# A change to a kernel

A Trainium2 kernel in raw Bass. Each change is traced through the code before it is run; then its result is given, and at the end why.

## The inputs

The reference program's inputs, by name, type and shape:

~~~text
x: float32 [64, 128, 128]
ctx_512: float32 [64, 120, 64]
L0_xattn_Wq: float32 [128, 128]
L0_xattn_Wkv: float32 [256, 64]
L0_xattn_Wo: float32 [128, 128]
L0_ffn_Wr: float32 [8, 128]
L0_ffn_br: float32 [8]
L0_ffn_W1: float32 [8, 512, 128]
L0_ffn_b1: float32 [8, 512]
L0_ffn_W2: float32 [8, 128, 512]
L0_ffn_b2: float32 [8, 128]
L1_xattn_ln1_g: float32 [128]
L1_xattn_ln1_b: float32 [128]
L1_xattn_ln2_g: float32 [128]
L1_xattn_ln2_b: float32 [128]
L1_xattn_a1_wq: float32 [16, 128, 32]
L1_xattn_a1_wk: float32 [16, 128, 32]
L1_xattn_a1_wv: float32 [16, 128, 32]
L1_xattn_a1_li1_w: float32 [512, 128]
L1_xattn_a1_li1_b: float32 [128]
L1_xattn_a1_lnx_g: float32 [128]
L1_xattn_a1_lnx_b: float32 [128]
L1_xattn_a1_lny_g: float32 [128]
L1_xattn_a1_lny_b: float32 [128]
L1_xattn_a1_ln3_g: float32 [128]
L1_xattn_a1_ln3_b: float32 [128]
L1_xattn_a1_li2_w: float32 [128, 512]
L1_xattn_a1_li2_b: float32 [512]
L1_xattn_a1_li3_w: float32 [512, 128]
L1_xattn_a1_li3_b: float32 [128]
L1_xattn_a2_wq: float32 [16, 128, 32]
L1_xattn_a2_wk: float32 [16, 64, 32]
L1_xattn_a2_wv: float32 [16, 64, 32]
L1_xattn_a2_li1_w: float32 [512, 128]
L1_xattn_a2_li1_b: float32 [128]
L1_xattn_a2_lnx_g: float32 [128]
L1_xattn_a2_lnx_b: float32 [128]
L1_xattn_a2_lny_g: float32 [64]
L1_xattn_a2_lny_b: float32 [64]
L1_xattn_a2_ln3_g: float32 [128]
L1_xattn_a2_ln3_b: float32 [128]
L1_xattn_a2_li2_w: float32 [128, 512]
L1_xattn_a2_li2_b: float32 [512]
L1_xattn_a2_li3_w: float32 [512, 128]
L1_xattn_a2_li3_b: float32 [128]
L1_ffn_router_w: float32 [128, 64]
L1_ffn_w1: float32 [64, 128, 128]
L1_ffn_w2: float32 [64, 64, 128]
~~~

## The kernel

This version passes the check below. Parts that the changes do not touch are left out, as marked.

~~~python
import concourse.bass as bass
from concourse import mybir
from contextlib import ExitStack
F32 = mybir.dt.float32
BF16 = mybir.dt.bfloat16
I32 = mybir.dt.int32
U32 = mybir.dt.uint32
ALU = mybir.AluOpType
ACT = mybir.ActivationFunctionType
AX = mybir.AxisListType
P = 128
TOK = 128
CTX = 120
LAT = 64
HEADS = 16
NG = 4
D0 = 8
D1 = 32
E0, FF0 = 8, 512
E1, TOPK, CAP, I1 = 64, 4, 128, 64
EPS = 1e-5
def positive(n):
    return not isinstance(n, int) or n > 0
class Unit:
    def __init__(self, base, i, per, r):
        self.base, self.i, self.per, self.r = base, i, per, r
# ... lines 27 to 30 left out
def build_program(nc, t, out, NB=64):
    NTOK = NB * TOK
    TILES0 = NB + E0
    PAD0 = NTOK
    SLOTS0 = E0 * NTOK + TILES0 * P
    SLOTS1 = E1 * CAP
    CROWS = TOPK * NTOK
# ... lines 38 to 41 left out
    list1_d = nc.dram_tensor("list1_d", (SLOTS1, 2), F32).ap()
    c_d = nc.dram_tensor("c_d", (CROWS, P), F32).ap()
    y127_d = nc.dram_tensor("y127_d", (E1, P), F32).ap()
    ctx = ExitStack()
    with ctx:
        def sb(name, shape, dt=F32):
            return ctx.enter_context(nc.sbuf_tensor(name, shape, dt))
        def sem(name):
            return ctx.enter_context(nc.semaphore(name))
        xres = sb("xres", [P, NB, P])
# ... lines 52 to 57 left out
        w1_1 = big[:, 0:8192].rearrange("p (e f) -> p e f", e=E1)
        w2_1 = big[:, 8192:12288].rearrange("p (e h) -> p e h", e=E1 // 2)
# ... lines 60 to 73 stand in the diff
        ltri = sb("ltri", [P, P], BF16)
        onesb = sb("onesb", [P, P], BF16)
        zeros = sb("zeros", [P, P])
        wqT0 = sb("wqT0", [P, P])
        wkvT0 = sb("wkvT0", [LAT, 2 * P])
        woT0 = sb("woT0", [P, P])
        wrT0 = sb("wrT0", [P, E0])
        br0 = sb("br0", [P, E0])
        rw1 = sb("rw1", [P, E1])
        wq, wk, wv, li1, li2, li3, bv = ([sb(f"{n}{a}", [P, 512]) for a in (1, 2)]
                                         for n in ("wq", "wk", "wv", "li1", "li2", "li3", "bv"))
        bq, bk, b2c = ([sb(f"{n}{a}", [P, 4]) for a in (1, 2)] for n in ("bq", "bk", "b2c"))
        li1b, li3b, g_ln, b_ln = ([sb(f"{n}{a}", [P, P]) for a in (1, 2)]
                                  for n in ("li1b", "li3b", "g_ln", "b_ln"))
        cols = sb("cols", [P, 2, 6])
        qT = sb("qT", [P, 2, 512])
        kT = sb("kT", [P, 512])
        kbd = sb("kbd", [P, NG, 512])
        vS = sb("vS", [P, 2, 512])
        nmax = sb("nmax", [P, 2, 4])
        prob = sb("prob", [P, 2, 512])
        pT = sb("pT", [P, 2, 512])
        pTm = sb("pTm", [P, 2, 512])
        den = sb("den", [P, 2, HEADS])
        rd = sb("rd", [P, HEADS])
        rdx = sb("rdx", [P, 512])
        rS = sb("rS", [P, 512])
        oT = sb("oT", [P, 2, 512])
        zS = sb("zS", [P, P])
        zT = sb("zT", [P, P])
# ... lines 104 to 107 left out
        xx = sb("xx", [P, P])
        shared = sb("shared", [P, 1024])
        xxb = shared[:, 0:512].rearrange("p (u d) -> p u d", d=P)
        hT = shared[:, 512:1024]
# ... lines 112 to 119 stand in the diff
        xnS = sb("xnS", [P, 2, P])
        xnT = sb("xnT", [P, P])
        st_h, st_x, st_c, st_3, st_n = (sb(n, [P, 10]) for n in
                                        ("st_h", "st_x", "st_c", "st_3", "st_n"))
        lg = sb("lg", [P, E1])
# ... lines 125 to 137 left out
        count1 = sb("count1", [P, E1])
        pos = sb("pos", [P, E1])
# ... lines 140 to 142 left out
        dest = sb("dest", [P, 2, 4], U32)
        pay = sb("pay", [P, 2, TOPK, 2])
# ... lines 145 to 160 left out
        nt_f = sb("nt_f", [1, E0])
        ends = sb("ends", [1, E0])
# ... lines 163 to 168 stand in the diff
        cb = [vS[:, 0, :], vS[:, 1, :], oT[:, 0, :], oT[:, 1, :]]
        poS = pT[:, 0, :].rearrange("p (b d) -> p b d", d=P)
        poT = pT[:, 1, :].rearrange("p (b d) -> p b d", d=P)
        csum2 = prob
# ... lines 173 to 179 stand in the diff
        s_const = sem("s_const")
# ... lines 181 to 184 left out
        s_made = sem("s_made")
        s_init = sem("s_init")
        s_c0 = sem("s_c0")
        s_prep = sem("s_prep")
        s_prep_pe = sem("s_prep_pe")
        s_q, s_k, s_v = sem("s_q"), sem("s_k"), sem("s_v")
        s_kd = [sem(f"s_kd{g}") for g in range(NG)]
# ... lines 192 to 195 left out
        s_pt = [sem("s_pt_even"), sem("s_pt_odd")]
        s_ptm = sem("s_ptm")
        s_pv = sem("s_pv")
        s_rd = sem("s_rd")
# ... lines 200 to 205 stand in the diff
        s_z, s_c = sem("s_z"), sem("s_c")
        s_ht = sem("s_ht")
        s_zT = sem("s_zT")
        s_qps, s_kps, s_vps = sem("s_qps"), sem("s_kps"), sem("s_vps")
# ... lines 210 to 213 left out
        s_xo = sem("s_xo")
        s_3var, s_3rstd = sem("s_3var"), sem("s_3rstd")
        s_z3, s_z3t, s_z3T = sem("s_z3"), sem("s_z3t"), sem("s_z3T")
        s_li2, s_gelu, s_li3 = sem("s_li2"), sem("s_gelu"), sem("s_li3")
        s_ss = sem("s_ss")
        s_sum = sem("s_sum")
        s_nvar, s_nrstd = sem("s_nvar"), sem("s_nrstd")
        s_xn, s_xnt, s_xnT = sem("s_xn"), sem("s_xnt"), sem("s_xnT")
        s_lgps = sem("s_lgps")
        s_lg = sem("s_lg")
        s_v8 = sem("s_v8")
# ... lines 225 to 228 left out
        s_cumr = sem("s_cumr")
        s_dest = sem("s_dest")
        s_xnd = [sem("s_xnd_even"), sem("s_xnd_odd")]
        s_sc = [sem("s_sc_even"), sem("s_sc_odd")]
        s_sc1 = [sem("s_sc1_even"), sem("s_sc1_odd")]
# ... lines 234 to 254 left out
        NINIT = -(-(SLOTS0 // P) // P) + 2
# ... lines 256 to 263 left out
            def n(self, each, k=0):
                return self.i * (self.per * each) + ((self.base + self.off) * each + k)
            def l(self, each, k=0):
                return self.i * (self.per * each) + (self.off * each + k)
            def b(self, each, k=0):
                return self.i * (2 * each) + (self.first * each + k)
            def gb(self, each, k=0):
                return self.i * (2 * each) + ((self.base + self.first) * each + k)
            def pair(self, each):
                return self.i * each + self.first // 2 * each
# ... lines 274 to 286 left out
        def pipeline_b(eng, half):
# ... lines 288 to 291 left out
            def fixed(p):
                def at(d):
                    q = p + d
                    if 2 <= q < 2 * NB - 2:
                        return seq(0, q + 2)
                    ends = {-2: (0, 0, 0), 0: (1, 1, 0), 2 * NB - 1: (2 * NB - 2, NB - 2, 1),
                            2 * NB + 1: (2 * NB - 1, NB - 1, 1)}
                    return Work(0, 4, *ends[q], NB) if q in ends else None
                return at
            for p in range(-6, 10):
                half(fixed(p))
# ... lines 303 to 309 stand in the diff
            for i in range(2):
# ... lines 311 to 325 left out
        def _(sp):
            x_v = t["x"].rearrange("b s d -> s b d")
# ... lines 328 to 333 stand in the diff
                              (rw1, "router")):
                sp.dma_start(dst[:, :], t[name]).then_inc(s_load0, 16)
            sp.dma_start(br0[:, :], t["br0"].partition_broadcast(P)).then_inc(s_load0, 16)
            def load_rest():
                sp.dma_start(xres[:, FIRST:NB, :], x_v[:, FIRST:NB, :]).then_inc(s_x[1], 16)
                sp.dma_start(ctx_sb[:, FIRST:NB, :], c_v[:, FIRST:NB, :]).then_inc(s_x[1], 16)
            def load_layer1():
                for a in range(2):
                    for n, dst in (("wq", wq), ("wk", wk), ("wv", wv), ("li1", li1), ("li2", li2),
                                   ("li3", li3), ("b2c", b2c)):
                        rows = LAT if (a == 1 and n in ("wk", "wv")) else P
                        sp.dma_start(dst[a][0:rows, :], t[f"{n}{a}"]).then_inc(s_load, 16)
                    for n, dst in (("li1b", li1b), ("li3b", li3b), ("g_ln", g_ln), ("b_ln", b_ln)):
                        sp.dma_start(dst[a][:, :], t[f"{n}{a}"].partition_broadcast(P)).then_inc(s_load, 16)
                    for k, n in enumerate(("lnxg", "lnxb", "lnyg", "lnyb", "ln3g", "ln3b")):
# ... lines 349 to 355 stand in the diff
                for at in range(0, rows, P):
                    n = min(P, rows - at)
                    sp.dma_start(list0_rows[at:at + n, :], padlist0[0:n, :]).then_inc(s_init, 16)
                list1_v = list1_d.rearrange("(p e) c -> p (e c)", e=E1)
                sp.dma_start(list1_v, padlist1[:, :].bitcast(F32)).then_inc(s_init, 16)
                sp.dma_start(xn0_d[NTOK:NTOK + P, :], zeros[:, :]).then_inc(s_init, 16)
# ... lines 362 to 411 left out
            def half_b(at):
                y, t3 = at(4), at(-3)
                if y and y.a == 0:
                    if positive(n := y.b(1, -1)):
                        sp.wait_ge(s_x2, n)
# ... lines 417 to 424 stand in the diff
            for s in range(2):
                sp.wait_ge(s_sc1[s], 64 * (NB // 2))
# ... lines 427 to 465 left out
        def _(pe):
# ... lines 467 to 483 left out
            def scores_ahead(u, h, g):
                if g < 2 and u:
                    scores(u, g + 2)
                if g >= 2 and h:
                    scores(h, g - 2)
            def transposes(u, g):
                T = u.T
                pe.wait_ge(s_exp, u.n(4, g + 1))
                if positive(n := u.n(2, g // 2)):
                    pe.wait_ge(s_pt[g % 2], n)
                for c in range(4):
                    last = tr(tbank[g % 2][0:T, c * P:(c + 1) * P],
                              prob[:, g % 2, c * T:(c + 1) * T], ident)
                last.then_inc(s_tr, 1)
# ... lines 498 to 519 left out
            def spread(u):
                pe.wait_ge(s_rd, u.n(1, 1))
                if positive(n := u.n(1, 0)):
                    pe.wait_ge(s_rs, n)
                for g in range(1 if u.base == 0 else 4):
                    w = slice(g * P, (g + 1) * P)
                    last = tr(dbank[:, w], rdx[:, w], ident)
                last.then_inc(s_r, 1)
            def router_transpose(v, b):
                pe.wait_ge(s_xn, v.gb(1, 1))
                tr(b[:, 0:P], xnS[:, v.bs, :], ident).then_inc(s_xnt, 1)
            def router_logits(v, b, w, n):
                pe.wait_ge(s_xnT, v.gb(1, 1))
                mm(b[:, 0:n], xnT[:, :], w[:, :], start=True, stop=True).then_inc(s_lgps, 1)
            def router_counts(v, b, n):
                pe.wait_ge(s_mask, v.gb(1, 1))
# ... lines 536 to 542 stand in the diff
                if h.base == 0:
                    pe.wait_ge(s_c, h.n(1, 1))
                elif h.a:
                    pe.wait_ge(s_c, h.gb(1, 1))
# ... lines 547 to 666 left out
            def project(h, b, w, x, T, done):
                for c in range(4):
# ... lines 669 to 751 stand in the diff
                pe.wait_ge(s_h, u.count(1, 1))
                pe.wait_ge(s_hT, u.count(1, -1))
                pe.nop(nofuse=True)
                tr(bank[4 + q][:, 0:P], glu[:, q, :], ident).then_inc(s_htr, 1)
# ... lines 756 to 804 left out
        def _(act):
# ... lines 806 to 816 left out
            def exps_ahead(u, h, g):
                if g < 2 and u:
                    exps(u, g + 2)
                if g >= 2 and h:
                    exps(h, g - 2)
            def pt_even(u, g):
                act.wait_ge(s_tr, u.n(4, g + 1))
                if positive(n := u.n(4, g - 1)):
                    act.wait_ge(s_pv, n)
                af(pT[0:u.T, 0, :], tbank[0][0:u.T, :], ACT.Copy).then_inc(s_pt[0], 1)
            def copy_spread(t, width):
                act.wait_ge(s_r, t.n(1, 1))
                if positive(n := t.n(1, 0)):
                    act.wait_ge(s_oT, n)
                af(rS[:, 0:width], dbank[:, 0:width], ACT.Copy).then_inc(s_rs, 1)
            def inputs_T(h):
                act.wait_ge(s_ht, h.n(1, 1))
                if h.base == 0 or h.a:
                    af(cT[:, :], m0[0:LAT, P:P + CTX], ACT.Copy)
                af(zT[:, :], m0[:, 0:P], ACT.Copy).then_inc(s_zT, 1)
            def copy_xnT(v, b):
                act.wait_ge(s_xnt, v.gb(1, 1))
                af(xnT[:, :], b[:, 0:P], ACT.Copy).then_inc(s_xnT, 1)
# ... lines 840 to 862 left out
            def relu(u, q):
                act.wait_ge(s_htr, u.count(1, 1))
                if positive(n := u.count(1, -1)):
                    act.wait_ge(s_yps, n)
# ... lines 867 to 908 stand in the diff
                act.wait_ge(s_h, u.count(1, -1))
                af(silu[:, q, 0:I1], bank[2 + q][:, 0:I1], ACT.Silu).then_inc(s_sil, 1)
            def last_slot(u, k, q):
                act.wait_ge(s_y, u.count(1, 1))
                af(ylast[96:128, k, :], bank[6 + q][96:128, 0:P], ACT.Copy).then_inc(s_yl, 1)
# ... lines 914 to 942 left out
        def _(pool):
            g_ = nc.gpsimd
            def rstd(st, rows=P, a=1.0, c=EPS):
                g_.tensor_scalar(st[0:rows, 8:9], st[0:rows, 7:8], a, c, ALU.mult, ALU.add)
                pool.drain()
                return g_.tensor_tensor(st[0:rows, 9:10], st[0:rows, 8:9], neghalf[0:rows, :], ALU.pow)
# ... lines 949 to 955 stand in the diff
                    pool.wait_ge(s_hvar, h2.n(1, 1))
                    pool.nop(nofuse=True)
                    rstd(st_h).then_inc(s_hrstd, 1)
                if t:
                    pool.wait_ge(s_nvar, t.n(1, 1))
# ... lines 961 to 980 left out
            def scatter(u, k, dst, idx):
                pool.wait_ge(s_y, u.count(1, 1))
                pool.nop(nofuse=True)
                g_.indirect_dma_start(out=dst, out_offset=bass.IndirectOffsetOnAxis(
                    ap=idx[:, k:k + 1].bitcast(U32), axis=0), in_=yS[:, k, :], in_offset=None,
                    bounds_check=dst.shape[0] - 1, oob_is_err=False)\
                    .then_inc(s_ysc[k], 16)
            def experts(n, base, src, dst, idx, ready):
# ... lines 989 to 994 left out
                def after(last):
                    for k in range(RING - LAG, RING):
                        scatter(Unit(base, last, RING, k), k, dst, idx)
# ... lines 998 to 1018 stand in the diff
                    if h2.a:
# ... lines 1020 to 1022 left out
                    if h2.a:
# ... lines 1024 to 1046 stand in the diff
                    rstd(st_x)
                    pool.drain()
                    pool.wait_ge(s_ht, h2.n(1, 0))
                    pool.nop(nofuse=True)
                    normalise(zS[:, :], xx[:, :], st_x).then_inc(s_z, 1)
                    if positive(n := h2.l(1, -3)):
                        pool.wait_ge(s_xo, n)
# ... lines 1054 to 1074 stand in the diff
            pool.wait_ge(s_c0, 16 * (CROWS // (4 * P)))
            def indices_there(u, k):
# ... lines 1077 to 1094 left out
        def _(dve):
            v_ = nc.vector
            def after():
                dve.drain()
            def copy(o, i):
                return v_.tensor_copy(o, i)
            def norm_stats(st, src, done, rows=P):
                v_.bn_stats(st[0:rows, 0:6], src)
                after()
                v_.bn_aggr(st[0:rows, 6:8], st[0:rows, 0:6]).then_inc(done, 1)
            def normalise(dst, src, st, rows=P):
                return v_.tensor_scalar(dst, src, st[0:rows, 6:7], st[0:rows, 9:10],
                                        ALU.subtract, ALU.mult)
# ... lines 1108 to 1115 left out
            def maxima_ahead(u, h, g):
                if g < 2 and u:
                    maxima(u, g + 2)
                if g >= 2 and h:
                    maxima(h, g - 2)
            def pt_odd(u, g):
                dve.wait_ge(s_tr, u.n(4, g + 1))
                if positive(n := u.n(4, g - 1)):
                    dve.wait_ge(s_pv, n)
                copy(pT[0:u.T, 1, :], tbank[1][0:u.T, :]).then_inc(s_pt[1], 1)
# ... lines 1126 to 1139 left out
            def finish_core(u, width):
                dve.wait_ge(s_rs, u.n(1, 1))
                dve.wait_ge(s_pv, u.n(4, 4))
                v_.tensor_tensor(oT[:, u.slot, 0:width], obank[:, 0:width], rS[:, 0:width],
                                 ALU.mult).then_inc(s_oT, 1)
            def bcast(col, n):
                return col.unsqueeze(2).to_broadcast([P, 4, n])
            v_.memset(zeros[:, :], 0.0).then_inc(s_made, 1)
            v_.memset(onesb[:, :], 1.0)
            v_.memset(count0[:, :], 0.0)
# ... lines 1150 to 1157 stand in the diff
            v_.tensor_scalar(wqT0[:, :], wqT0[:, :], float(D0) ** -0.5, None, ALU.mult)\
                .then_inc(s_made, 1)
            dve.wait_ge(s_x[0], 32)
            def project_a(h):
                s = h.slot
                dve.wait_ge(s_qps, h.n(1, 1))
# ... lines 1164 to 1262 left out
            v_.tensor_scalar(stile[:, :], etile[:, :], float(NTOK), None, ALU.mult)
            after()
# ... lines 1265 to 1270 stand in the diff
                if a:
                    after()
                copy(tmp[0:rk, :], cols[0:rk, a, 3:4].to_broadcast([rk, P])).then_inc(s_prep, 1)
# ... lines 1274 to 1340 left out
            def second_norm(h):
# ... lines 1342 to 1350 left out
                after()
                norm_stats(st_x, xx[:, :], s_xvar)
# ... lines 1353 to 1372 stand in the diff
                dve.nop(nofuse=True)
                v_.max(out=v8[:, :], in_=lg[:, :])
                after()
                v_.tensor_scalar(nv0[:, :], v8[:, 0:1], -1.0, None, ALU.mult).then_inc(s_v8, 1)
# ... lines 1377 to 1382 left out
                after()
                v_.tensor_reduce(mask_f[:, :], oh4[:, :, :].rearrange("p k e -> p e k"), AX.X, ALU.add)
# ... lines 1385 to 1402 stand in the diff
                v_.tensor_tensor(oh4s[:, :, :], oh4[:, :, :],
                                 posw[:, :].unsqueeze(1).to_broadcast([P, TOPK, E1]), ALU.mult)
# ... lines 1405 to 1408 left out
                v_.tensor_scalar(pay_i[:, s, :, 0], pay_i[:, s, :, 0], 2.0 * P, None, ALU.add)
# ... lines 1410 to 1458 stand in the diff
                    if positive(n := t.l(1, 0)):
                        dve.wait_ge(s_ss, n)
                    v_.tensor_tensor(xo[:, :], m0[:, 0:P], xxb[:, t.ring, :], ALU.add)\
# ... lines 1462 to 1478 stand in the diff
            after()
# ... lines 1480 to 1537 left out
                step_c(0, k)
# ... lines 1539 to 1560 stand in the diff
    for s in range(2):
# ... lines 1562 to 1565 left out
def layouts(np, a):
    c = np.ascontiguousarray
# ... lines 1568 to 1573 stand in the diff
    o["wrT0"] = c(a["L0_ffn_Wr"].T)
# ... lines 1575 to 1605 left out
    NB = a["x"].shape[0]
# ... lines 1607 to 1613 left out
~~~

## The check

Each version is built for the chip and then run in the instruction-level simulator with its race detector on. The run must end, and the outputs must be finite and agree with the reference within bounds. A version can fail by a data race, a semaphore race, a deadlock, NaN or inf, wrong values, a read of memory that it has not written, or a refusal by the build. The simulator fills memory that was never written with NaN and refuses most reads of bytes that still belong to an earlier tile. The race detector takes semaphore waits and drains, with what follows from them, as order. Queue order serves between TensorE's matmuls and transposes, except in the row-tile case below; on another engine it does not order a compute instruction's write after an earlier compute instruction's read, whatever the distance. It also counts as data races, when nothing orders them, two engines on one PSUM bank and 32-partition quadrant, reads included; two matmuls from different row tiles of one tiling mode into one bank and quadrant; and two Pool instructions in which different Q7 cores both read or both write the same 16 partitions, the cores being counted from each operand's start partition. A wait on an engine's compute instruction covers its earlier compute instructions. Most reads of SBUF or PSUM bytes last written under another tensor's name are refused, padding included.

## Change 1, to the kernel above

~~~diff
--- before.py
+++ after.py
@@ -60,14 +60,13 @@
         cst = sb("cst", [P, CST_WIDTH])
         cst_i = sb("cst_i", [P, CSTI_WIDTH], I32)
         ident = cst[:, 0:128]
-        ltri_f = cst[:, 128:256]
-        ones_h = cst[:, 256:384].rearrange("p (g c) -> p g c", g=NG)
-        ones32 = cst[:, 384:416]
-        iota64 = cst[:, 416:480]
-        slot0 = cst[:, 480:488]
-        kmask = cst[:, 488:492]
-        neghalf = cst[:, 493:494]
-        tilenum = cst[0:1, 494:494 + TILES0]
+        ones32 = cst[:, 128:160]
+        iota64 = cst[:, 160:224]
+        slot0 = cst[:, 224:232]
+        kmask = cst[:, 232:236]
+        neghalf = cst[:, 236:237]
+        tilenum = cst[0:1, 238:238 + TILES0]
+        pick = cst[:, 318:830].rearrange("p (c t) -> p c t", c=4)
         padlist0 = cst_i[:, 0:128]
         padlist1 = cst_i[:, 128:256]
         tokid = cst_i[:, 256:258]
@@ -112,8 +111,8 @@
         b2bc0 = shared[:, :].rearrange("p (e d) -> p e d", e=E0)
         xo = sb("xo", [P, P])
         ss = sb("ss", [P, P])
-        ssa = sb("ssa", [P, P])
-        ssb = sb("ssb", [P, P])
+        ssa = woT0
+        ssb = zeros
         xp = sb("xp", [P, 2, P])
         z3 = sb("z3", [P, P])
         z3T = sb("z3T", [P, P])
@@ -163,6 +162,12 @@
         etile, stile, btile = (rS[0:1, at:at + TILES0] for at in (0, P, 2 * P))
         etile_i = sb("etile_i", [1, TILES0], I32)
         base_i = sb("base_i", [1, TILES0], I32)
+        kT2 = pTm
+        pTb = kbd
+        pTmb = (prob, pT)
+        nm = padlist0.bitcast(F32)
+        nmT = padlist1.bitcast(F32)
+        lnden = rdx
         list1 = kbd[:, 0, 0:2 * (E1 + 4)].rearrange("p (e c) -> p e c", c=2)
         list1_i = list1.bitcast(I32)
         y127 = kbd[0:E1, 1, 0:P]
@@ -173,7 +178,9 @@
         acc = pTm[:, 0, :].rearrange("p (b d) -> p b d", d=P)
         acc2 = pTm[:, 1, :].rearrange("p (b d) -> p b d", d=P)
         outS = kT[:, :].rearrange("p (b d) -> p b d", d=P)
-        bank = [ctx.enter_context(nc.psum_tensor(f"bank{i}", [P, 512], F32)) for i in range(8)]
+        core = ctx.enter_context(nc.psum_tensor("core", [P, 4, 512], F32))
+        bank = [core[:, i, :] for i in range(4)]
+        bank += [ctx.enter_context(nc.psum_tensor(f"bank{i}", [P, 512], F32)) for i in range(4, 8)]
         sbank, tbank = bank[0:2], bank[2:4]
         obank, dbank = bank[4], bank[5]
         m0, m1 = bank[6], bank[7]
@@ -200,6 +207,10 @@
         s_r = sem("s_r")
         s_rs = sem("s_rs")
         s_oT = sem("s_oT")
+        s_score, s_nm, s_nmt, s_nmT = sem("s_score"), sem("s_nm"), sem("s_nmt"), sem("s_nmT")
+        s_scoreT, s_pexp, s_pmask = sem("s_scoreT"), sem("s_pexp"), sem("s_pmask")
+        s_den, s_ln, s_rden = sem("s_den"), sem("s_ln"), sem("s_rden")
+        s_val, s_oTb = sem("s_val"), sem("s_oTb")
         s_hvar, s_hrstd = sem("s_hvar"), sem("s_hrstd")
         s_xvar, s_xrstd = sem("s_xvar"), sem("s_xrstd")
         s_cvar, s_crstd = sem("s_cvar"), sem("s_crstd")
@@ -303,7 +314,7 @@
             with eng.Fori(3, NPAIR - 1) as i:
                 for r in range(4):
                     half(lambda d: seq(i, r + d))
-            for p in range(2 * NB - 6, 2 * NB + 7):
+            for p in range(2 * NB - 6, 2 * NB + 8):
                 half(fixed(p))
         def ring_rounds(eng, n, step, after):
             rounds = n // RING
@@ -328,6 +339,7 @@
             c_v = t["ctx"].rearrange("b s d -> s b d")
             sp.dma_start(cst[:, :], t["cst"]).then_inc(s_const, 16)
             sp.dma_start(cst_i[:, :], t["cst_i"]).then_inc(s_const, 16)
+            sp.dma_start(xx[:, :], t["ltri"]).then_inc(s_const, 16)
             sp.dma_start(xres[:, 0:FIRST, :], x_v[:, 0:FIRST, :]).then_inc(s_x[0], 16)
             sp.dma_start(ctx_sb[:, 0:FIRST, :], c_v[:, 0:FIRST, :]).then_inc(s_x[0], 16)
             for dst, name in ((wqT0, "wqT0"), (wkvT0, "wkvT0"), (woT0, "woT0"), (wrT0, "wrT0"),
@@ -349,7 +361,7 @@
                         rows = LAT if (a == 1 and n.startswith("lny")) else P
                         sp.dma_start(cols[0:rows, a, k:k + 1], t[f"{n}{a}"]).then_inc(s_load, 16)
             def start_lists():
-                sp.wait_ge(s_const, 32)
+                sp.wait_ge(s_const, 48)
                 sp.wait_ge(s_made, 2)
                 rows = SLOTS0 // P
                 list0_rows = list0_d.rearrange("(r q) o -> r (q o)", q=P)
@@ -417,8 +429,6 @@
                         sp.nop(nofuse=True)
                     sp.dma_start(yb[:, y.bs, :], y0_d[bass.ds(y.batch * P, P), :])\
                         .then_inc(s_y0[y.bs], 16)
-                if at(1):
-                    spread_keys(at(1))
                 if t3 and t3.a:
                     store_xn(t3, xn1_d)
             pipeline_b(sp, half_b)
@@ -536,7 +546,7 @@
                 mm(b[:, 0:n], ltri[:, :], mask_b[:, 0:n], start=True, stop=True)
                 mm(b[:, n:2 * n], onesb[:, :], mask_b[:, 0:n], start=True, stop=True)\
                     .then_inc(s_cum, 1)
-            pe.wait_ge(s_const, 32)
+            pe.wait_ge(s_const, 48)
             pe.wait_ge(s_load0, 16 * 6)
             pe.wait_ge(s_made, 4)
             def inputs_T(h):
@@ -669,83 +679,122 @@
                     last = mm(b[:, c * T:(c + 1) * T], w[:, c * P:(c + 1) * P], x,
                               start=True, stop=True)
                 last.then_inc(done, 1)
+            def score_rows(u):
+                s, T = u.slot, u.T
+                pe.wait_ge(s_q, u.n(1, 1))
+                pe.wait_ge(s_k, u.n(1, 1))
+                if positive(n := u.l(2, 0)):
+                    pe.wait_ge(s_pexp, n)
+                for c in range(4):
+                    for g in range(NG):
+                        r = slice(32 * g, 32 * g + 32)
+                        last = mm(core[:, g, c * T:(c + 1) * T], qT[r, s, c * P:(c + 1) * P],
+                                  kT2[r, s, c * T:(c + 1) * T], start=True, stop=True)
+                last.then_inc(s_score, 1)
+            def denominators(t):
+                pe.wait_ge(s_pexp, t.l(2, 2))
+                for g in range(NG):
+                    for c in range(4):
+                        last = mm(dbank[32 * c:32 * c + 32, g * P:(g + 1) * P],
+                                  ones32[0:t.T, :], pTb[0:t.T, g, c * P:(c + 1) * P],
+                                  start=True, stop=True)
+                last.then_inc(s_den, 1)
+            def values_b(t):
+                s, T = t.slot, t.T
+                pe.wait_ge(s_v, t.n(1, 1))
+                if t.a == 0:
+                    pe.wait_ge(s_pmask, t.b(2, 2))
+                for g in range(NG):
+                    w = pTb[:, g, :] if t.a else pTmb[g // 2][:, g % 2, :]
+                    for c in range(4):
+                        last = mm(obank[32 * c:32 * c + 32, g * P:(g + 1) * P],
+                                  vS[0:T, s, (4 * c + g) * 32:(4 * c + g + 1) * 32],
+                                  w[0:T, c * P:(c + 1) * P], start=True, stop=True)
+                last.then_inc(s_val, 1)
+            def score_columns(u):
+                s, T = u.slot, u.T
+                pe.wait_ge(s_nmT, u.l(1, 1))
+                for c in range(4):
+                    for g in range(NG):
+                        r = slice(32 * g, 32 * g + 32)
+                        mm(core[0:T, g, c * P:(c + 1) * P], kT2[r, s, c * T:(c + 1) * T],
+                           qT[r, s, c * P:(c + 1) * P], start=(c == 0), stop=False,
+                           skip_group_check=True)
+                    for g in range(NG):
+                        r = slice(32 * g, 32 * g + 32)
+                        last = mm(core[0:T, g, c * P:(c + 1) * P], pick[r, c, 0:T], nmT[r, :],
+                                  start=False, stop=(c == 3), skip_group_check=True)
+                last.then_inc(s_scoreT, 1)
             def half_b(at):
-                u, t, t2, t3, t4, h, h2 = at(0), at(-1), at(-2), at(-3), at(-4), at(1), at(2)
+                u, t, t2, t3, t4, t5, h, h2 = (at(0), at(-1), at(-2), at(-3), at(-4), at(-5),
+                                               at(1), at(2))
                 y = cT if h and h.a else zT
-                scores_ahead(u, h, 0)
                 if u:
-                    transposes(u, 0)
+                    score_rows(u)
+                if t:
+                    if u:
+                        pe.wait_ge(s_v, u.n(1, 1))
+                    denominators(t)
+                    values_b(t)
+                if t3:
+                    pe.wait_ge(s_gelu, t3.l(1, 1))
+                if t2:
+                    pe.wait_ge(s_z3, t2.l(1, 1))
+                    tr(m1[:, 0:P], z3[:, :], ident).then_inc(s_z3t, 1)
+                if t4 and t4.a:
+                    pe.wait_ge(s_xn, t4.gb(1, 1))
+                    tr(m1[:, P:2 * P], xnS[:, t4.bs, :], ident).then_inc(s_xnt, 1)
+                if t2:
+                    pe.wait_ge(s_z3T, t2.l(1, 1))
+                if t4 and t4.a:
+                    pe.wait_ge(s_xnT, t4.gb(1, 1))
+                if t3:
+                    for c in range(4):
+                        last = mm(m1[:, 0:P], hT[:, c * P:(c + 1) * P], li3[t3.a][:, c * P:(c + 1) * P],
+                                  start=(c == 0), stop=(c == 3))
+                    last.then_inc(s_li3, 1)
                 if h:
                     pe.wait_ge(s_zT, h.n(1, 1))
-                    project(h, m0, wq[h.a], zT[:, :], TOK, s_qps)
+                if u:
+                    pe.wait_ge(s_nm, u.l(1, 1))
+                    tr(m0[:, 0:P], nm[:, :], ident).then_inc(s_nmt, 1)
+                if h:
+                    if t:
+                        pe.wait_ge(s_ln, t.l(1, 1))
+                    project(h, dbank, wk[h.a][0:h.rk, :], y[:, :], h.T, s_kps)
+                if u:
+                    score_columns(u)
+                if h:
+                    if t:
+                        pe.wait_ge(s_oTb, t.l(1, 1))
+                    project(h, obank, wq[h.a], zT[:, :], TOK, s_qps)
                 if t2:
                     if t3:
                         pe.wait_ge(s_sum, t3.l(1, 1))
-                    pe.wait_ge(s_z3, t2.l(1, 1))
-                    tr(m1[:, 0:P], z3[:, :], ident).then_inc(s_z3t, 1)
-                if t:
-                    if t4 and t4.a:
-                        pe.wait_ge(s_lg, t4.gb(1, 1))
-                    spread(t)
-                    values(t, 3)
-                if h:
-                    pe.wait_ge(s_q, h.n(1, 1))
-                    project(h, m0, wk[h.a][0:h.rk, :], y[:, :], h.T, s_kps)
-                scores_ahead(u, h, 1)
-                if u:
-                    transposes(u, 1)
-                if t2:
-                    pe.wait_ge(s_z3T, t2.l(1, 1))
                     for c in range(4):
                         last = mm(m1[:, c * P:(c + 1) * P], li2[t2.a][:, c * P:(c + 1) * P],
                                   z3T[:, :], start=True, stop=True)
                     last.then_inc(s_li2, 1)
-                if h:
-                    pe.wait_ge(s_k, h.n(1, 1))
-                    mm(m0[0:h.T, :], y[:, :], wv[h.a][0:h.rk, :], start=True, stop=True)\
-                        .then_inc(s_vps, 1)
-                if u:
-                    values(u, 0)
-                scores_ahead(u, h, 2)
-                if u:
-                    transposes(u, 2)
                 if t:
-                    if h:
-                        pe.wait_ge(s_v, h.n(1, 1))
-                    pe.wait_ge(s_oT, t.n(1, 1))
+                    pe.wait_ge(s_oTb, t.l(1, 1))
                     for g in range(4):
                         last = mm(m0[:, 0:P], oT[:, t.slot, g * P:(g + 1) * P],
                                   li1[t.a][:, g * P:(g + 1) * P], start=(g == 0), stop=(g == 3))
                     last.then_inc(s_li1, 1)
-                if t and (t3 and t3.a or t4 and t4.a):
-                    pe.wait_ge(s_rs, t.n(1, 1))
-                if t3 and t3.a:
-                    router_transpose(t3, dbank)
+                if h:
+                    pe.wait_ge(s_k, h.n(1, 1))
+                    mm(dbank[0:h.T, :], y[:, :], wv[h.a][0:h.rk, :], start=True, stop=True)\
+                        .then_inc(s_vps, 1)
+                if t:
+                    pe.wait_ge(s_xo, t.l(1, 1))
                 if t4 and t4.a:
-                    router_counts(t4, dbank, E1)
-                if u:
-                    values(u, 1)
-                scores_ahead(u, h, 3)
-                if u:
-                    transposes(u, 3)
-                if t2:
-                    pe.wait_ge(s_gelu, t2.l(1, 1))
-                    for c in range(4):
-                        last = mm(m1[:, 0:P], hT[:, c * P:(c + 1) * P], li3[t2.a][:, c * P:(c + 1) * P],
-                                  start=(c == 0), stop=(c == 3))
-                    last.then_inc(s_li3, 1)
-                if t3 and t3.a:
-                    router_logits(t3, dbank, rw1, E1)
-                if u:
-                    values(u, 2)
+                    router_logits(t4, m0, rw1, E1)
+                    pe.wait_ge(s_lg, t4.gb(1, 1))
+                if t5 and t5.a:
+                    router_counts(t5, m0, E1)
+                    pe.wait_ge(s_cumr, t5.gb(1, 1))
                 if h2:
-                    if t:
-                        pe.wait_ge(s_xo, t.l(1, 1))
-                    elif h:
-                        pe.wait_ge(s_v, h.n(1, 1))
                     inputs_T(h2)
-                if t4 and t4.a:
-                    pe.wait_ge(s_cumr, t4.gb(1, 1))
             pipeline_b(pe, half_b)
             pe.wait_ge(s_w1, 32)
             def glu_t(u, q):
@@ -867,42 +916,53 @@
                 af(h0T[:, q, :], bank[4 + q][:, :], ACT.Relu).then_inc(s_hT, 1)
             ring_rounds(act, TILES0, lambda i, k, more: relu(Unit(0, i, RING, k), k % 2),
                         lambda last: None)
+            def keys(h):
+                act.wait_ge(s_kps, h.l(1, 1))
+                T = h.T
+                for c in range(4):
+                    last = af(kT2[:, h.slot, c * T:(c + 1) * T], dbank[:, c * T:(c + 1) * T],
+                              ACT.Identity, bias=bk[h.a][:, c:c + 1])
+                last.then_inc(s_k, 1)
             def half_b(at):
-                u, t, t2, t3, t4, h, h2 = at(0), at(-1), at(-2), at(-3), at(-4), at(1), at(2)
-                if u:
-                    pt_even(u, 0)
+                u, t, t2, t4, t5, h = at(0), at(-1), at(-2), at(-4), at(-5), at(1)
+                if h:
+                    inputs_T(h)
+                if t:
+                    act.wait_ge(s_den, t.l(1, 1))
+                    af(lnden[:, :], dbank[:, :], ACT.Ln).then_inc(s_ln, 1)
+                    act.wait_ge(s_ln, t.l(1, 1))
+                    if positive(n := t.l(1, 0)):
+                        act.wait_ge(s_oTb, n)
+                    af(rS[:, :], lnden[:, :], ACT.Exp, scale=-1.0).then_inc(s_rden, 1)
+                if t4 and t4.a:
+                    act.wait_ge(s_xnt, t4.gb(1, 1))
                 if t2:
                     act.wait_ge(s_z3t, t2.l(1, 1))
                     af(z3T[:, :], m1[:, 0:P], ACT.Copy).then_inc(s_z3T, 1)
-                if t:
-                    copy_spread(t, 512)
-                exps_ahead(u, h, 0)
-                exps_ahead(u, h, 1)
                 if t4 and t4.a:
-                    act.wait_ge(s_v8, t4.b(1, 1))
+                    af(xnT[:, :], m1[:, P:2 * P], ACT.Copy).then_inc(s_xnT, 1)
+                if u:
+                    act.wait_ge(s_nmt, u.l(1, 1))
+                    af(nmT[:, :], m0[:, 0:P], ACT.Copy).then_inc(s_nmT, 1)
+                if h:
+                    keys(h)
+                if u:
+                    act.wait_ge(s_scoreT, u.l(1, 1))
+                    if positive(n := u.l(1, 0)):
+                        act.wait_ge(s_val, n)
+                    for k in range(2):
+                        af(pTb[0:u.T, 2 * k:2 * k + 2, :], core[0:u.T, 2 * k:2 * k + 2, :], ACT.Exp)\
+                            .then_inc(s_pexp, 1)
+                if t5 and t5.a:
+                    act.wait_ge(s_v8, t5.b(1, 1))
                     af(expl[:, :], lg[:, :], ACT.Exp, bias=nv0[:, :], accum_out=esum[:, :])
                     af(e4[:, :], v8[:, 0:TOPK], ACT.Exp, bias=nv0[:, :]).then_inc(s_el, 1)
                 if t2:
                     act.wait_ge(s_li2, t2.l(1, 1))
-                    if positive(n := t2.l(1, 0)):
-                        act.wait_ge(s_li3, n)
                     for c in range(4):
                         last = af(hT[:, c * P:(c + 1) * P], m1[:, c * P:(c + 1) * P], ACT.Gelu,
                                   bias=b2c[t2.a][:, c:c + 1])
                     last.then_inc(s_gelu, 1)
-                if u:
-                    pt_even(u, 2)
-                exps_ahead(u, h, 2)
-                if t3 and t3.a:
-                    copy_xnT(t3, dbank)
-                exps_ahead(u, h, 3)
-                if t3 and t3.a:
-                    act.wait_ge(s_lgps, t3.gb(1, 1))
-                    if positive(n := t3.b(1, 0)):
-                        act.wait_ge(s_dest, t3.gb(1, 0))
-                    af(lg[:, :], dbank[:, 0:E1], ACT.Copy).then_inc(s_lg, 1)
-                if h2:
-                    inputs_T(h2)
             pipeline_b(act, half_b)
             def silu_part(u, q):
                 act.wait_ge(s_hps, u.count(1, 1))
@@ -949,7 +1009,7 @@
             def normalise(dst, src, st, rows=P):
                 return g_.tensor_scalar(dst, src, st[0:rows, 6:7], st[0:rows, 9:10],
                                         ALU.subtract, ALU.mult)
-            pool.wait_ge(s_const, 32)
+            pool.wait_ge(s_const, 48)
             def half_a(at):
                 t, t3, h2 = at(-1), at(-3), at(2)
                 if h2:
@@ -998,21 +1058,32 @@
                 ring_rounds(pool, n, step, after)
             for s in range(2):
                 pool.wait_ge(s_xnd[s], 16 * (NB // 2))
+            pool.wait_ge(s_c0, 16 * (CROWS // (4 * P)))
             experts(TILES0, 0, xn0_d, y0_d, ids,
                     lambda u, k: pool.wait_ge(s_ids[k], u.i * 16 + 16))
-            def mask_chunk(u, g):
-                pool.wait_ge(s_pt[g % 2], u.n(2, g // 2 + 1))
+            def mask_pair(u, k):
+                pool.wait_ge(s_pexp, u.l(2, k + 1))
                 pool.nop(nofuse=True)
-                pool.wait_ge(s_pv, u.n(4, g - 1))
-                pool.nop(nofuse=True)
-                g_.affine_select(out=pTm[:, g % 2, :], in_=pT[:, g % 2, :], compare_op=ALU.is_gt,
-                                 fill=0.0, base=0, pattern=[[0, 4], [-1, P]],
-                                 channel_multiplier=1).then_inc(s_ptm, 1)
+                if k == 0 and positive(n := u.l(1, 0)):
+                    pool.wait_ge(s_val, n)
+                    pool.nop(nofuse=True)
+                g_.affine_select(out=pTmb[k][:, :, :].rearrange("p g (c s) -> p (g c) s", c=4),
+                                 in_=pTb[:, 2 * k:2 * k + 2, :].rearrange("p g (c s) -> p (g c) s", c=4),
+                                 compare_op=ALU.is_gt, fill=0.0, base=0, pattern=[[0, 8], [-1, P]],
+                                 channel_multiplier=1).then_inc(s_pmask, 1)
             def half_b(at):
-                u, t, t2, t3, t5, h2 = at(0), at(-1), at(-2), at(-3), at(-5), at(2)
-                masked = u and u.a == 0
-                if masked:
-                    mask_chunk(u, 0)
+                u, t, t2, t3, t6, h2 = at(0), at(-1), at(-2), at(-3), at(-6), at(2)
+                if t2:
+                    g_.tensor_tensor(ssa[:, :], xxb[:, t2.ring, :], xo[:, :], ALU.add)
+                    pool.drain()
+                    if t2.a:
+                        g_.tensor_tensor(ssb[:, :], ssa[:, :], xres[:, t2.batch, :], ALU.add)
+                        pool.drain()
+                    if positive(n := t2.l(1, 0)):
+                        pool.wait_ge(s_sum, n)
+                        pool.nop(nofuse=True)
+                    g_.tensor_tensor(ss[:, :], (ssb if t2.a else ssa)[:, :], li3b[t2.a][:, :], ALU.add)\
+                        .then_inc(s_ss, 1)
                 if h2:
                     pool.wait_ge(s_hvar, h2.n(1, 1))
                     pool.nop(nofuse=True)
@@ -1024,23 +1095,10 @@
                         pool.wait_ge(s_cvar, h2.b(1, 1))
                         pool.nop(nofuse=True)
                         rstd(st_c, CTX).then_inc(s_crstd, 1)
-                if masked:
-                    mask_chunk(u, 1)
                 if t3 and t3.a:
                     pool.wait_ge(s_nvar, t3.gb(1, 1))
                     pool.nop(nofuse=True)
                     rstd(st_n).then_inc(s_nrstd, 1)
-                if t2:
-                    g_.tensor_tensor(ssa[:, :], xxb[:, t2.ring, :], xo[:, :], ALU.add)
-                    pool.drain()
-                    if t2.a:
-                        g_.tensor_tensor(ssb[:, :], ssa[:, :], xres[:, t2.batch, :], ALU.add)
-                        pool.drain()
-                    if positive(n := t2.l(1, 0)):
-                        pool.wait_ge(s_sum, n)
-                        pool.nop(nofuse=True)
-                    g_.tensor_tensor(ss[:, :], (ssb if t2.a else ssa)[:, :], li3b[t2.a][:, :], ALU.add)\
-                        .then_inc(s_ss, 1)
                 if h2:
                     pool.wait_ge(s_xvar, h2.l(1, 1))
                     pool.nop(nofuse=True)
@@ -1054,21 +1112,21 @@
                         pool.nop(nofuse=True)
                     g_.tensor_tensor(xxb[:, h2.ring, :], xx[:, :], li1b[h2.a][:, :], ALU.add)\
                         .then_inc(s_xxb, 1)
-                if masked:
-                    mask_chunk(u, 2)
-                    mask_chunk(u, 3)
+                if t6 and t6.a:
+                    pool.wait_ge(s_dest, t6.gb(1, 1))
+                    pool.nop(nofuse=True)
+                    for k in range(TOPK):
+                        g_.indirect_dma_start(out=list1_d, out_offset=bass.IndirectOffsetOnAxis(
+                            ap=dest[:, t6.bs, k:k + 1], axis=0), in_=pay[:, t6.bs, k, :],
+                            in_offset=None, bounds_check=SLOTS1 - 1, oob_is_err=False)\
+                            .then_inc(s_sc1[t6.bs], 16)
+                if u and u.a == 0:
+                    mask_pair(u, 0)
+                    mask_pair(u, 1)
                 if t:
                     pool.wait_ge(s_3var, t.l(1, 1))
                     pool.nop(nofuse=True)
                     rstd(st_3).then_inc(s_3rstd, 1)
-                if t5 and t5.a:
-                    pool.wait_ge(s_dest, t5.gb(1, 1))
-                    pool.nop(nofuse=True)
-                    for k in range(TOPK):
-                        g_.indirect_dma_start(out=list1_d, out_offset=bass.IndirectOffsetOnAxis(
-                            ap=dest[:, t5.bs, k:k + 1], axis=0), in_=pay[:, t5.bs, k, :],
-                            in_offset=None, bounds_check=SLOTS1 - 1, oob_is_err=False)\
-                            .then_inc(s_sc1[t5.bs], 16)
             pipeline_b(pool, half_b)
             for s in range(2):
                 pool.wait_ge(s_xnd[s], 16 * NB)
@@ -1150,8 +1208,8 @@
             v_.memset(count1[:, :], 0.0)
             v_.memset(vS[:, :, :], 0.0)
             v_.memset(kbd[:, :, :], 0.0).then_inc(s_made, 1)
-            dve.wait_ge(s_const, 32)
-            copy(ltri[:, :], ltri_f).then_inc(s_made, 1)
+            dve.wait_ge(s_const, 48)
+            copy(ltri[:, :], xx[:, :]).then_inc(s_made, 1)
             for s in range(2):
                 copy(pay_i[:, s, :, 0], cst_i[:, 258 + 4 * s:262 + 4 * s])
             dve.wait_ge(s_load0, 16 * 6)
@@ -1265,6 +1323,8 @@
             v_.scalar_tensor_tensor(base_i[:, :], btile[:, :], float(P), stile[:, :], ALU.mult, ALU.add)
             copy(etile_i[:, :], etile[:, :]).then_inc(s_map, 1)
             SCALE = float(D1) ** -0.5
+            dve.wait_ge(s_init, 16 * NINIT)
+            v_.memset(nm[:, :], 0.0)
             dve.wait_ge(s_load, 16 * N_LOADS)
             for a in range(2):
                 rk = LAT if a else P
@@ -1353,20 +1413,12 @@
             def queries(h):
                 dve.wait_ge(s_qps, h.n(1, 1))
                 v_.tensor_tensor(qT[:, h.slot, :].rearrange("p (c t) -> p c t", c=4),
-                                 m0[:, :].rearrange("p (c t) -> p c t", c=4),
+                                 obank[:, :].rearrange("p (c t) -> p c t", c=4),
                                  bcast(bq[h.a][:, :], TOK), ALU.add).then_inc(s_q, 1)
-            def keys(h):
-                T = h.T
-                dve.wait_ge(s_kps, h.l(1, 1))
-                dve.wait_ge(s_kd[3], h.n(16, 0))
-                v_.tensor_tensor(kT[:, 0:4 * T].rearrange("p (c t) -> p c t", c=4),
-                                 m0[:, 0:4 * T].rearrange("p (c t) -> p c t", c=4),
-                                 bcast(bk[h.a][:, :], T), ALU.add).then_inc(s_k, 1)
             def values(h):
                 T = h.T
                 dve.wait_ge(s_vps, h.l(1, 1))
-                dve.wait_ge(s_pv, h.n(4, -4))
-                v_.tensor_tensor(vS[0:T, h.slot, :], m0[0:T, :], bv[h.a][0:T, :], ALU.add)\
+                v_.tensor_tensor(vS[0:T, h.slot, :], dbank[0:T, :], bv[h.a][0:T, :], ALU.add)\
                     .then_inc(s_v, 1)
             def choose(v):
                 dve.wait_ge(s_lg, v.gb(1, 1))
@@ -1385,18 +1437,18 @@
                 after()
                 copy(mask_b[:, :], mask_f[:, :]).then_inc(s_mask, 1)
             def positions(v):
-                if positive(n := v.pair(64)):
-                    dve.wait_ge(s_sc1[v.bs], n)
                 dve.wait_ge(s_cum, v.gb(1, 1))
-                v_.tensor_tensor(pos[:, :], dbank[:, 0:E1], count1[:, :], ALU.add)
-                after()
-                v_.tensor_tensor(count1[:, :], dbank[:, E1:2 * E1], count1[:, :], ALU.add)\
+                v_.tensor_tensor(pos[:, :], m0[:, 0:E1], count1[:, :], ALU.add)
+                after()
+                v_.tensor_tensor(count1[:, :], m0[:, E1:2 * E1], count1[:, :], ALU.add)\
                     .then_inc(s_cumr, 1)
                 v_.scalar_tensor_tensor(posw[:, :], pos[:, :], float(E1), iota64, ALU.mult, ALU.add)
                 v_.scalar_tensor_tensor(over[:, :], pos[:, :], float(CAP), mask_f[:, :],
                                         ALU.is_ge, ALU.mult).then_inc(s_pos, 1)
             def destinations(v):
                 s = v.bs
+                if positive(n := v.pair(64)):
+                    dve.wait_ge(s_sc1[v.bs], n)
                 dve.wait_ge(s_pos, v.b(1, 1))
                 dve.wait_ge(s_el, v.b(1, 1))
                 v_.reciprocal(rsum[:, :], esum[:, :])
@@ -1410,49 +1462,47 @@
                 v_.tensor_scalar(pay[:, s, :, 1], e4[:, :], rsum[:, :], None, ALU.mult)
                 after()
                 copy(dest[:, s, :], dest_f[:, :]).then_inc(s_dest, 1)
+            def row_maxima(u):
+                T = u.T
+                dve.wait_ge(s_score, u.l(1, 1))
+                v_.tensor_reduce(nm[:, :].rearrange("p (g k) -> p g k", g=NG)[:, :, 0:4],
+                                 core[:, :, 0:4 * T].rearrange("p g (c t) -> p g c t", c=4),
+                                 AX.X, ALU.max, negate=True).then_inc(s_nm, 1)
             def half_b(at):
-                u, t, t2, t3, t4, t5 = at(0), at(-1), at(-2), at(-3), at(-4), at(-5)
+                u, t, t2, t3, t4, t5, t6 = (at(0), at(-1), at(-2), at(-3), at(-4), at(-5), at(-6))
                 h, h2 = at(1), at(2)
-                maxima_ahead(u, h, 0)
                 if t2:
                     dve.wait_ge(s_3rstd, t2.l(1, 1))
                     normalise(z3[:, :], xo[:, :], st_3).then_inc(s_z3, 1)
-                if h:
-                    queries(h)
+                if u:
+                    row_maxima(u)
+                if t:
+                    dve.wait_ge(s_rden, t.l(1, 1))
+                    dve.wait_ge(s_val, t.l(1, 1))
+                    v_.tensor_tensor(oT[:, t.slot, :], obank[:, :], rS[:, :], ALU.mult)\
+                        .then_inc(s_oTb, 1)
+                if t3:
+                    dve.wait_ge(s_ss, t3.l(1, 1))
+                    dve.wait_ge(s_li3, t3.l(1, 1))
+                    dst = xres[:, t3.batch, :] if t3.a else xp[:, t3.bs, :]
+                    v_.tensor_tensor(dst, m1[:, 0:P], ss[:, :], ALU.add).then_inc(s_sum, 1)
+                    after()
+                    if t3.a:
+                        norm_stats(st_n, xres[:, t3.batch, :], s_nvar)
                 if h2:
-                    if h2.a:
-                        dve.wait_ge(s_sum, t3.l(1, 1))
-                        dve.nop(nofuse=True)
                     first_norm(h2)
                     if h2.a:
                         context_norm(h2, 0)
-                if t:
-                    finish_core(t, 512)
-                if t3 and t3.a:
-                    dve.wait_ge(s_sum, t3.l(1, 1))
-                    dve.nop(nofuse=True)
-                    norm_stats(st_n, xres[:, t3.batch, :], s_nvar)
-                if h:
-                    keys(h)
-                maxima_ahead(u, h, 1)
-                if t4 and t4.a:
-                    choose(t4)
-                if u:
-                    pt_odd(u, 1)
-                if h:
-                    values(h)
+                if t6 and t6.a:
+                    destinations(t6)
+                if t5 and t5.a:
+                    choose(t5)
                 if h2:
                     second_norm(h2)
-                if t3 and t3.a:
-                    dve.wait_ge(s_nrstd, t3.gb(1, 1))
-                    dve.wait_ge(s_xnd[t3.bs], t3.pair(16) + 16 * (NB // 2))
-                    normalise(xnS[:, t3.bs, :], xres[:, t3.batch, :], st_n).then_inc(s_xn, 1)
-                if t5 and t5.a:
-                    destinations(t5)
-                maxima_ahead(u, h, 2)
-                if h2:
                     if h2.a:
                         context_norm(h2, 1)
+                if h:
+                    queries(h)
                 if t:
                     dve.wait_ge(s_li1, t.n(1, 1))
                     dve.wait_ge(s_xxb, t.l(1, 1))
@@ -1462,17 +1512,17 @@
                         .then_inc(s_xo, 1)
                     after()
                     norm_stats(st_3, xo[:, :], s_3var)
-                maxima_ahead(u, h, 3)
-                if u:
-                    denominators(u)
-                    pt_odd(u, 3)
+                if h:
+                    values(h)
                 if t4 and t4.a:
-                    positions(t4)
-                if t2:
-                    dve.wait_ge(s_ss, t2.l(1, 1))
-                    dve.wait_ge(s_li3, t2.l(1, 1))
-                    dst = xres[:, t2.batch, :] if t2.a else xp[:, t2.bs, :]
-                    v_.tensor_tensor(dst, m1[:, 0:P], ss[:, :], ALU.add).then_inc(s_sum, 1)
+                    dve.wait_ge(s_lgps, t4.gb(1, 1))
+                    copy(lg[:, :], m0[:, 0:E1]).then_inc(s_lg, 1)
+                if t5 and t5.a:
+                    positions(t5)
+                if t3 and t3.a:
+                    dve.wait_ge(s_nrstd, t3.gb(1, 1))
+                    dve.wait_ge(s_xnd[t3.bs], t3.pair(16) + 16 * (NB // 2))
+                    normalise(xnS[:, t3.bs, :], xres[:, t3.batch, :], st_n).then_inc(s_xn, 1)
             pipeline_b(dve, half_b)
             dve.wait_ge(s_l1, 16)
             v_.memset(list1[:, E1:E1 + 4, :], 0.0)
@@ -1539,22 +1589,21 @@
             with dve.Fori(1, NB // RC) as i:
                 for k in range(RC):
                     step_c(i, k)
-CST_WIDTH = 494 + 80
+CST_WIDTH = 238 + 80 + 512
 CSTI_WIDTH = 256 + 2 + 8
 def constants(np, NB):
     ntok = NB * TOK
     c = np.zeros((P, CST_WIDTH), np.float32)
     p = np.arange(P)
     c[:, 0:128] = np.eye(P)
-    c[:, 128:256] = p[:, None] < p[None, :]
-    for g in range(NG):
-        c[:, 256 + 32 * g + 8 * g:256 + 32 * g + 8 * g + 8] = 1.0
-    c[:, 384:416] = 1.0
-    c[:, 416:480] = np.arange(E1)
-    c[:, 480:488] = np.arange(E0) * ntok
-    c[:, 488:492] = (p[:, None] // D0) % 4 == np.arange(4)
-    c[:, 493] = -0.5
-    c[:, 494:574] = np.arange(80)
+    c[:, 128:160] = 1.0
+    c[:, 160:224] = np.arange(E1)
+    c[:, 224:232] = np.arange(E0) * ntok
+    c[:, 232:236] = (p[:, None] // D0) % 4 == np.arange(4)
+    c[:, 236] = -0.5
+    c[:, 238:318] = np.arange(80)
+    for k in range(4):
+        c[p % 32 == k, 318 + 128 * k:318 + 128 * k + 128] = 1.0
     n = np.zeros((P, CSTI_WIDTH), np.int32)
     n[:, 0:128] = ntok + np.arange(P)
     n[:, 128:256:2] = (TOPK * ntok + p)[:, None]
@@ -1568,6 +1617,7 @@
     o = {"x": a["x"], "ctx": a["ctx_512"]}
     NB = a["x"].shape[0]
     o["cst"], o["cst_i"] = constants(np, NB)
+    o["ltri"] = np.triu(np.ones((P, P), np.float32), 1)
     o["wqT0"] = c(a["L0_xattn_Wq"].T)
     o["wkvT0"] = c(a["L0_xattn_Wkv"].T)
     o["woT0"] = c(a["L0_xattn_Wo"].T.reshape(4, 4, D0, P).transpose(1, 0, 2, 3).reshape(P, P))
~~~

### Trace

1. Hunks in order.
- `cst` is relaid: `ltri_f` and `ones_h` go, `pick` takes columns 318:830.
- `ssa = woT0`, `ssb = zeros`.
- Aliases: `kT2 = pTm`, `pTb = kbd`, `pTmb = (prob, pT)`, `nm` and `nmT` on the padlists, `lnden = rdx`.
- Banks 0 to 3 become one tensor `core`.
- Twelve new semaphores.
- The tail of `pipeline_b` gains one half.
- SP loads `ltri` into `xx`; `s_const` waits go from 32 to 48 on SP, PE, Pool and DVE; `spread_keys` leaves phase B.
- PE: `score_rows`, `denominators`, `values_b`, `score_columns`, new `half_b` (K and V in `dbank`, Q in `obank`, router in `m0` and `m1`).
- ACT: `keys`, Ln and Exp, copies, Exp into `pTb`.
- Pool: `s_c0` wait before `experts`, `mask_pair`, `ss` block first, scatter at `t6`.
- DVE: `nm` memset, `row_maxima`, new sources, reordered `half_b`.
- Host: constants and `ltri`.

2. Constants. 238 + 80 = 318 and 318 + 512 = 830 = `CST_WIDTH`. `TILES0` = 72 fits 80. Three DMAs give 48 on `s_const`. `xx` is filled by DMA, and DVE copies it after the wait for 48.

3. Aliases. Does `ssb` overwrite `zeros` under a DMA read? The `xn0_d` fill counts in `s_init`; DVE waits `16 * NINIT` and Pool follows DVE through `s_hvar`. The new `s_c0` wait stands before `experts`; which DMA raises `s_c0` is left out. The `nm` memset follows the `s_init` wait that covers both padlist DMAs. `nmT` is first written behind `s_nmt`, `s_nm`, hence behind that wait too. The aliases are views of the same tensors, so names do not change.

4. Loop range. The last item is at q = 2NB+1; `t6` reaches it at p = 2NB+7, and `range(..., 2 * NB + 8)` includes it. `at(-6)` at p = 10 asks `seq` for `r + d` = -6; `seq` is left out.

5. Row tiles. `score_rows` uses `r = 32g` as row tile and `core[:, g]` as bank, one bank per row tile. `score_columns` keeps the same pairing, so no two row tiles meet in one bank. Accumulation: `start=(c == 0)` clears the bits of bank g; the `pick` matmul adds on columns 0:128; for c = 1 the score matmul finds clear bits and overwrites, then `pick` adds. The Trainium skill, "PSUM — Partial Sum Buffer", names this idiom as working for disjoint columns. With T = 120 all four quadrants are covered.

6. Values. `nm[p, 32g+c]` holds minus the maximum of head (c, g); `nmT` row 32g+c carries it; `pick[r, c]` is 1 on row 32g+c, so it is added per query. `vS` head 4c+g matches chunk c, rows 32g. Denominators come from unmasked `pTb`; the old `denominators` is left out.

7. `core`. `score_rows(u)` waits `s_pexp >= u.l(2,0)`, the previous Exp pair. `row_maxima` waits `s_score`. `score_columns` waits `s_nmT`, behind `s_nmt` and `s_nm`, so the maxima read is over. ACT waits `s_scoreT`. The cycle is ordered.

8. `pTb` and `pTmb`. Exp for u waits `s_val >= u.l(1,0)`, which covers `denominators(t)` and `values_b(t)`; for t.a == 0 `values_b` waited `s_pmask`, so the mask read is done. `mask_pair` k = 0 waits the same `s_val`. Both close.

9. `dbank`, middle half p. `denominators(t)` waits `s_v(u)`, DVE's V read of half p-1. K projection waits `s_ln(t)`. V matmul waits `s_k(h)`. At the end, with u absent, no V was written in half p-1 and the V of t was waited in `values_b`'s own or the earlier half's `s_v`. Ordered.

10. `obank`. `values_b(t)` overwrites Q of u, read under `s_q(u)`, waited in `score_rows(u)`. Q projection waits `s_oTb(t)`. `lnden` is rewritten after Exp of the previous half: Exp, `s_rden`, `s_oTb`, PE wait, `s_den` gives the order. `rS` is guarded by `s_oTb`.

11. `m0`. ACT `inputs_T(h)` reads; the `nm` transpose follows `s_zT(h)`. The li1 matmul follows `s_nmT(u)`. Then `s_xo(t)`, `s_lg`, `s_cumr` each precede the next PE write. Start-up p = -2 and -1 (item 0 as h2, then h): `at(1)` at p = -2 is absent, so nothing overlaps. `zT` is rewritten behind `s_ht`, after PE's last reads.

12. `m1`. The transposes wait `s_gelu(t3)`. The z3T copy waits `s_xnt` and `s_z3t`, so ACT starts after both PE writes. li3 waits `s_z3T` and `s_xnT`; li2 waits `s_sum(t3)`. With t2 absent and t4.a present (p = 2NB+5): t3 = 2NB+2 is absent; last `m1` reader is DVE's sum of item 2NB+1 at p = 2NB+4, before `s_xn`. At p = 2NB+3 (t2 = 2NB+1, t3 absent, t4 = 2NB-1): the earlier Gelu belongs to an absent item; DVE's sum for 2NB-1 came at 2NB+2, before normalise z3 and `s_z3`. `hT`: Gelu waits `s_li2`, later on PE than li3.

13. Pool `ss` block. It now stands first and reads `xo` and `xxb` with no wait of its own. The last Pool step of half p-1 waits `s_3var` for the same item, raised after the `xo` write. DVE's next `xo` write waits `s_ss >= t.l(1,0)`. Is the `ssa` rewrite ordered after the previous `ss` read of `ssa` or `ssb`? `rstd` holds `pool.drain()` and ran for t in half p-1. All operands start at partition 0. This closes.

14. Router tiles. `lg` write for t4 at half p: earlier readers are `choose` and ACT's `expl` of the previous a-item, which alternate, so t5 of half p-1. In half p that item is t6, and `destinations(t6)` waits `s_el` before the copy. `choose` drains after its max; lines 1377 to 1382 are left out, with `after()` following. `choose(t5)` still waits `s_lg`, now raised by DVE itself. `xnT` is rewritten behind `s_xnt`, later on PE than the logits. `esum` and `e4`: rewritten behind `s_v8`, after `destinations` with its drains.

15. `first_norm` lost its `s_sum` wait; the sum and `after()` now precede it on DVE, and with t3 absent the old wait did not apply to an existing item. `nm` rewrite: `s_score(u+1)` follows the transpose on PE. Away from the ends of `pipeline_b`, the `vS` slot of h equals that of t; `s_vps(h)` follows `values_b(t)`. `kT2` and `qT` likewise follow the earlier score reads. `xo` rewrite against normalise z3: the `after()` in the t3 block, or `s_li1` behind PE's `s_z3` wait.

16. Deadlock. DVE `queries(h)` needs `s_oTb(t)`, raised earlier in its half. `second_norm(h2)` needs Pool's rstd, placed after the `ss` block, whose `s_sum(t3)` comes early on DVE. PE's `s_xn(t4)` comes from the end of DVE half p-1, needing `s_nrstd` of Pool half p-1. `router_counts(t5)` needs `choose(t5)`, before `positions`. Pool's `s_z` waits `s_ht(h)` from half p-1. SP's `store_xn(t3)` is unchanged. No cycle appears.

17. Counts. `s_pexp` 2 per item, `s_pmask` 2 per a == 0 item, `s_k` and `s_v` one per item as before. `Work.off` is left out.

18. Weighing. No printed line leaves two accesses unordered. The riskiest new accesses are the `score_columns` accumulation, closed by `start=(c == 0)` with one bank per row tile, and the `m1` sharing, closed by the `s_xnt` wait before the z3T copy. The phase A to B handover of `kbd`, `pTm`, `prob` and `woT0` rests on left-out lines, so a data race is the main alternative. The forecast is a pass.

Verdict before the run: it passes the check (chance of passing: 57 in 100).

### Result

The version passed the check. It also gave the right result on a Trainium2 chip.

## Why change 1 passed

A near version failed with a data race:

~~~text
PsumBankConflict: PSUM bank conflict (core 0): Activation READ(bank7) and the earlier PE WRITE(bank7) both use PSUM bank 7, partitions 0-31, and nothing orders them: the earlier instruction is PE instruction #4488 and engine Activation is only synchronized with PE instructions through #4487.
Prior Instruction I-5494 :  PE Matmult wait:S[s_xn]>=65 out=[dt.float32@bank7_set+128:[[512, 128], [1, 128]]] in=[dt.float32@cst_set:[[830, 128], [1, 128]], dt.float32@xnS_set:[[256, 128], [1, 128]]] start_tensor_calc=True stop_tensor_calc=True is_transpose=True tile_size=(128, 128) tile_position=(0, 0)  update:S[s_xnt]++1
[cut]
~~~

From that version to this one:

~~~diff
--- before.py
+++ after.py
@@ -935,9 +935,10 @@
                         act.wait_ge(s_oTb, n)
                     af(rS[:, :], lnden[:, :], ACT.Exp, scale=-1.0).then_inc(s_rden, 1)
+                if t4 and t4.a:
+                    act.wait_ge(s_xnt, t4.gb(1, 1))
                 if t2:
                     act.wait_ge(s_z3t, t2.l(1, 1))
                     af(z3T[:, :], m1[:, 0:P], ACT.Copy).then_inc(s_z3T, 1)
                 if t4 and t4.a:
-                    act.wait_ge(s_xnt, t4.gb(1, 1))
                     af(xnT[:, :], m1[:, P:2 * P], ACT.Copy).then_inc(s_xnT, 1)
                 if u:
~~~

The tightest place is `m1` (bank 7), which the change now shares between two back-to-back PE transposes: `tr(m1[:, 0:P], z3[:, :], ident)` raising `s_z3t`, then `tr(m1[:, P:2 * P], xnS[:, t4.bs, :], ident)` raising `s_xnt`. ACT's copy `af(z3T[:, :], m1[:, 0:P], ACT.Copy)` reads other columns, but the Trainium skill, "PSUM — Partial Sum Buffer", states that two engines on one bank and quadrant collide even at different addresses.

The line that keeps it right is `act.wait_ge(s_xnt, t4.gb(1, 1))` standing before that copy, so ACT starts only after both transposes. In the near version this wait stood just before the `xnT` copy. The message names the PE side: I-5494 waits `s_xn>=65`, reads `xnS`, writes `bank7_set+128` and raises `s_xnt`, which is the second transpose. ACT was synchronized through #4487, one short of #4488. The ACT instruction is cut from the message; it is likely the `z3T` copy, which waited only on `s_z3t`.

The next PE write to `m1`, the `li3` group, follows waits on `s_z3T` and `s_xnT`, so both reads have ended. This version was also right on the chip; the near version on a chip: not run.

The trace in hindsight. Step 12 decided it: the `z3T` copy waits `s_xnt` and `s_z3t`. Step 12 also says "last `m1` reader is DVE's sum of item 2NB+1 at p = 2NB+4, before `s_xn`". Item 2NB+1 is t2 at p = 2NB+3, t3 at 2NB+4, t4 at 2NB+5; at 2NB+3 ACT reads `m1` for Gelu, earlier than that sum, so the claim stands. Step 9 gives a false reason for the end: at p = 2NB, t is item 2NB-1 and u is absent, so no `s_v` wait stands before `denominators(t)` writes `dbank`; the one in `values_b` comes later, and half 2NB-1 skipped its own because its t is absent. The order holds through PE's `s_nm` wait in half 2NB-1, since DVE's `row_maxima` there follows its V read. Steps 3, 4, 6, 14 and 17 rested on left-out lines (`s_c0`, `seq`, the old `denominators`, `choose`, `Work`). The pass settles those, and the phase handover doubt of step 18, for the schedule that was checked.

To carry over. When a change packs two PE outputs into different columns of one PSUM bank and quadrant, and the second PE write does not wait for the read of the first, check that the first ACT or DVE read of that bank waits for the later PE write as well as its own, and that the next PE write waits for every read.
